# A change to a kernel

A Trainium2 kernel in raw Bass. Each change is traced through the code before it is run; then its result is given, and at the end why.

## The inputs

The reference program's inputs, by name, type and shape:

~~~text
L0_attn_hidden_states: float32 [1, 1024, 512]
L0_attn_wq: float32 [512, 512]
L0_attn_bq: float32 [512]
L0_attn_wk: float32 [512, 512]
L0_attn_bk: float32 [512]
L0_attn_wv: float32 [512, 512]
L0_attn_bv: float32 [512]
L0_attn_wl: float32 [512, 512]
L0_attn_bl: float32 [512]
L0_ffn_gate: float32 [8, 16]
L0_ffn_kernel: float32 [512, 512]
L0_ffn_bias: float32 [512]
L0_ffn_lora_A: float32 [16, 32, 512]
L0_ffn_lora_B: float32 [16, 512, 32]
L0_ffn_lora_A_shared: float32 [32, 512]
L0_ffn_lora_B_shared: float32 [512, 32]
L0_c: float32 [1, 512]
L0_wmod: float32 [512, 3072]
~~~

## The kernel

This version passes the check below. Parts that the changes do not touch are left out, as marked.

~~~python
from contextlib import ExitStack
from concourse import mybir
F32 = mybir.dt.float32
F32R = mybir.dt.float32r
ALU = mybir.AluOpType
ACT = mybir.ActivationFunctionType
AX_X = mybir.AxisListType.X
AX_XY = mybir.AxisListType.XY
P = 128
BANKS = 8
BANK = 512
EPS = 1e-5
GATE_FLOOR = 0.25
WARM = 32
def out_parts(NB, hid):
    parts = [(j, slice(0, hid)) for j in range(NB - 1)]
    return parts + [(NB - 1, slice(0, hid // 2)), (NB - 1, slice(hid // 2, hid))]
def bank_plan(NB, IC, NSH, NCT):
    def half(k, n):
        return range(k * n, (k + 1) * n)
    uses = [("h_t", i, "a") for i in half(0, IC)]
    uses += [("mod_attn", i, "v") for i in range(2)]
    uses += [("wk_t", i, "v") for i in range(IC)]
    uses += [("k", i, "a") for i in half(0, IC)]
    uses += [("wq_t", i, "v") for i in range(IC)]
    uses += [("h_t", i, "a") for i in half(1, IC)]
    uses += [("q", i, "a") for i in half(0, IC)]
    uses += [("mod_ffn", 0, "v"), ("gate_attn", 0, "v"), ("gate_ffn", 0, "v")]
    uses += [("k", i, "a") for i in half(1, IC)]
    uses += [("wv_t", i, "v") for i in range(IC)]
    uses += [("scores", s, "a") for s in half(0, NSH)]
    uses += [("q", i, "a") for i in half(1, IC)]
    uses += [("v", i, "a") for i in half(0, IC)]
    uses += [("scores", s, "a") for s in half(1, NSH)]
    uses += [("v", i, "a") for i in half(1, IC)]
    uses += [("ctx", s, "v") for s in half(0, NSH)]
    uses += [("b_t", i, "a") for i in range(IC)]
    uses += [("as_t", 0, "a"), ("bs_t", 0, "v")]
    uses += [("ctx_t", i, "v") for i in half(0, NCT)]
    uses += [("b_eff", 0, "v"), ("b_eff", 1, "v")]
    uses += [("ctx", s, "v") for s in half(1, NSH)]
    uses += [("h2_t", 0, "a")]
    uses += [("a_eff", 0, "a"), ("ctx_t", NCT, "v"), ("ctx_t", NCT + 1, "v")]
    uses += [("a_eff", 1, "a"), ("ctx_t", NCT + 2, "v"), ("ctx_t", NCT + 3, "v")]
    uses += [("h2_t", 1, "a")]
    uses += [("a_eff", i, "a") for i in range(2, IC)]
    for j in range(NB):
        if 0 < j < NB - 1:
            uses += [("h2_t", j + 1, "a")]
        uses += [("ax", j, "v"), ("out", j, "v")]
    uses += [("out", NB, "v")]
    return uses
def adaln_block(nc, x, wq, bq, wk, bk, wv, bv, gate, kern, bias, lora_a, lora_b, lora_as, lora_bs, cond, wmod, out):
    tokens, hid = x.shape[1], x.shape[2]
    lora_n, rank = lora_a.shape[0], lora_a.shape[1]
    D = 16
    H = hid // D
    NB = tokens // P
    IC = hid // P
    HALF = 2
    SLOT = 4
    NBH = NB // HALF
    SIDE = 2
    STACK = 2
    QUAD = SIDE * STACK
    HT = tokens // HALF
    NG2 = HT // (SLOT * QUAD)
    GP = SIDE * NG2
    GB = BANK // (SLOT * H)
    NSH = NG2 // GB
    NCH = NSH // 2
    CH = 2 * BANK
    RCH = CH // H
    NCT = D // 4
    SCALE = float(D) ** -0.5
    W = IC * hid
    NH = IC * HT
    XN_ACT = range(1, NBH)
    XN_DVE = NB - len(XN_ACT)
    QCOLS = SLOT * H * GP // 4
    assert NB == 8 and IC == 4 and H == 32 and gate.shape[0] == NB and lora_n * rank == hid and rank == 32
    NG = P // rank
    uses = bank_plan(NB, IC, NSH, NCT)
    parts = out_parts(NB, hid)
    use_no = {(s, i): u for u, (s, i, _) in enumerate(uses)}
    with ExitStack() as ctx:
        def sb(name, cols, dt=F32):
            return ctx.enter_context(nc.sbuf_tensor(name, [P, cols], dt))
        def sem(name):
            return ctx.enter_context(nc.semaphore(name))
        KB = 1024
        area = -(-nc.sbuf_base // 32) * 32
        sb("area", 192 * KB // 4)
        def at(name, kb, cols, dt=F32):
            return nc.alloc_sbuf_tensor_at(name, [P, cols], dt, offset=area + kb * KB)[:]
        wm_attn_r = at("wm_attn", 0, 2 * W)
# ... lines 97 to 115 left out
        wk_hi, wk_lo = at("wk_hi", 112, W, F32R), at("wk_lo", 120, W, F32R)
# ... lines 117 to 137 left out
        ones = sb("ones", P)
# ... lines 139 to 144 left out
        silu = sb("silu", 4 * IC)
# ... lines 146 to 151 left out
        rstd = sb("rstd", NB)
# ... lines 153 to 156 left out
        ps = ctx.enter_context(nc.psum_tensor("ps", [P, BANKS * BANK], F32))
        def chunked(reg):
            return reg.rearrange("p (c n) -> p c n", c=IC)
        xn = [t.rearrange("p (j n) -> p j n", j=NBH) for t in x_r]
        xr = [t.rearrange("p (j n) -> p j n", j=NBH) for t in xres_r]
        xr_ds = [t.rearrange("p (s h d) -> p d s h", s=SLOT, d=D) for t in xres_r]
        xn2 = xn2_r.rearrange("p (j n) -> p j n", j=NBH)
        wm_attn = chunked(wm_attn_r)
        wk_nat, wq_nat, wv_nat = chunked(wk_nat_r), chunked(wq_nat_r), chunked(wv_nat_r)
        sign_tmp = wm_next[0][:, 0:hid]
        k_st, q_st, v_st = [stage_k0, stage_k1], [stage_q0, stage_q1], [stage_v0, stage_v1]
        k_n = [t.rearrange("p (n c) -> p c n", c=IC) for t in k_st]
        q_n = [t.rearrange("p (n c g) -> p c n g", n=SLOT * STACK, c=IC) for t in q_st]
        k_sa = [t.rearrange("p (s a n) -> p s a n", s=SLOT, a=STACK) for t in k_st]
        q_sa = [t.rearrange("p (s a n) -> p s a n", s=SLOT, a=STACK) for t in q_st]
# ... lines 172 to 196 left out
        psum_written = sem("psum_written")
        dve_emptied = sem("dve_emptied")
        act_emptied = sem("act_emptied")
        dve_chain = sem("dve_chain")
        pool_chain = sem("pool_chain")
        cond_in = sem("cond_in")
        wm_attn_in = [sem(f"wm_attn_in{c}") for c in range(IC)]
        wm_rest_in = [sem(f"wm_rest_in{c}") for c in range(IC)]
        wm_begun = sem("wm_begun")
        wm_used = sem("wm_used")
        x_in = [sem(f"x_in{j}") for j in range(NB)]
        wk_in = [sem(f"wk_in{c}") for c in range(IC)]
        wq_in = sem("wq_in")
# ... lines 210 to 223 left out
        ident_made = sem("ident_made")
        diag_zero = sem("diag_zero")
        q2_zero = sem("q2_zero")
        w_hi_made = sem("w_hi_made")
# ... lines 228 to 247 left out
        xn_ready = sem("xn_ready")
        shift_ready = sem("shift_ready")
        xn_by_act = sem("xn_by_act")
# ... lines 251 to 262 left out
        ones_made = sem("ones_made")
        eps_made = sem("eps_made")
        def row(s, a):
            return (s % 2 * SLOT + s // 2 * STACK + a) * D
        def bank(stage, i):
            b = use_no[stage, i] % BANKS
            return ps[:, b * BANK:(b + 1) * BANK]
        def written(stage, i):
            return use_no[stage, i] + 1
        def emptied(stage, i):
            u = use_no[stage, i]
            who = uses[u][2]
            return (dve_emptied if who == "v" else act_emptied), sum(1 for w in uses[:u + 1] if w[2] == who)
        block = ctx.enter_context(nc.Block())
        @block.sync
        def _(sp):
            sp.dma_start(silu[:, 0:IC], cond[0].rearrange("(c p) -> p c", p=P),
                         allow_slow_non_contiguous=True).then_inc(cond_in, 16)
            wm = wmod.rearrange("(c p) n -> p c n", p=P)
            x_rows = x[0].rearrange("(j p) n -> p j n", p=P)
            def load_x(j):
                sp.dma_start(xn[j // NBH][:, j % NBH, :], x_rows[:, j, :]).then_inc(x_in[j], 16)
            for j in range(NBH):
                load_x(j)
            for c in range(IC):
                sp.dma_start(wm_attn[:, c, :], wm[:, c, 0:2 * hid]).then_inc(wm_attn_in[c], 16)
            for c in range(IC):
                sp.dma_start(wk_nat[:, c, :],
                             wk.rearrange("(h c d) n -> c d h n", c=IC, d=D)[c]).then_inc(wk_in[c], 16)
            for c in range(IC):
                sp.dma_start(wq_nat[:, c, :],
                             wq.rearrange("(h c d) n -> c d h n", c=IC, d=D)[c]).then_inc(wq_in, 16)
            for j in range(NBH, NB):
                load_x(j)
            def load_wm(chunks):
                for c in chunks:
                    sp.dma_start(([wm_sum] + wm_next)[c], wm[:, c, 2 * hid:6 * hid]).then_inc(wm_rest_in[c], 16)
            load_wm((0, 1))
            for n, bias_row in enumerate((bk, bq)):
                for c in range(IC):
                    sp.dma_start(b_col[:, n * IC + c:n * IC + c + 1],
                                 bias_row.rearrange("(h c d) -> c d h", c=IC, d=D)[c],
                                 allow_slow_non_contiguous=True).then_inc(b_col_in, 16)
            sp.dma_start(b_col[:, 2 * IC:3 * IC], bv.rearrange("(p c) -> p c", c=IC),
                         allow_slow_non_contiguous=True).then_inc(b_col_in, 16)
            sp.dma_start(gate_all, gate.rearrange("b n -> (b n)").partition_broadcast(P)).then_inc(gate_in, 16)
            load_wm((2, 3))
            sp.dma_start(wv_nat, wv.rearrange("(p c) n -> p c n", c=IC)).then_inc(wv_in, 16)
            sp.dma_start(bs_nat, lora_bs.rearrange("(c p) r -> p c r", p=P)).then_inc(lsh_in, 16)
            def to_diagonal(rows, dst, done):
                for s in range(SLOT):
                    for a in range(STACK):
                        sp.dma_start(dst(s, a), rows[:, s, a, :]).then_inc(done, 16)
            def k_to_diagonal(k):
                sp.wait_ge(diag_zero, SLOT * (k + 1))
                sp.wait_ge(*emptied("k", (k + 1) * IC - 1))
                to_diagonal(k_sa[k], lambda s, a: diag_s[k][row(s, a):row(s, a) + D, s, :], k_diag_in[k])
            def q_to_diagonal(k):
                sp.wait_ge(q2_zero, 2 * STACK)
                sp.wait_ge(*emptied("q", (k + 1) * IC - 1))
                to_diagonal(q_sa[k], lambda s, a: q2_a[row(s, a):row(s, a) + D, a, :], q_diag_in[k])
            def v_to_diagonal(k):
                sp.wait_ge(psum_written, written("scores", (k + 1) * NSH - 1))
                sp.wait_ge(*emptied("v", (k + 1) * IC - 1))
                for b in range(SIDE):
                    for a in range(STACK):
                        q = b * STACK + a
                        t = a * SIDE + b
                        sp.dma_start(diag_s[k][H * q:H * (q + 1), t, :], v_q[k][:, t, :]).then_inc(v_diag_in[k], 16)
# ... lines 332 to 352 left out
            def tail_rows(src):
                return src[0:rank, :].bitcast(F32).unsqueeze(1).to_broadcast([rank, NB, hid])
# ... lines 355 to 373 left out
        def _(pool):
# ... lines 375 to 380 left out
            def take_lo(k):
                for i in range(IC):
                    c = slice(i * BANK, (i + 1) * BANK)
                    pool.wait_ge(h_hi_made, k * IC + i + 1)
                    nc.gpsimd.tensor_tensor(hT_lo[k][:, c], h_full[:, c], hT_hi[k][:, c].bitcast(F32),
                                            ALU.subtract).then_inc(h_split, 1)
            def clear(k, quarters):
                for s in quarters:
                    nc.gpsimd.memset(diag_s[k][:, s, :], 0.0).then_inc(diag_zero, 1)
# ... lines 390 to 405 left out
            def shift_rows(c):
                pool.wait_ge(max_ready, c + 1)
                rows = s_rows[c // NCH][:, c % NCH]
                nc.gpsimd.tensor_tensor(rows, rows,
                                        rmax[:, c % 2 * RCH:(c % 2 + 1) * RCH].unsqueeze(2).to_broadcast([P, RCH, H]),
                                        ALU.subtract).then_inc(shifted, 1)
            def normalise_rows(c):
                pool.wait_ge(inv_ready, c + 1)
                rows = s_rows[c // NCH][:, c % NCH]
                nc.gpsimd.tensor_tensor(rows, rows,
                                        rinv[:, c % 2 * RCH:(c % 2 + 1) * RCH].unsqueeze(2).to_broadcast([P, RCH, H]),
                                        ALU.mult).then_inc(normed, 1)
            def gate_ctx(s, n):
                pool.wait_ge(*emptied("ctx", s + n - 1))
                part = ctx_q[:, :, s % NSH * GB:(s % NSH + n) * GB, :]
                nc.gpsimd.tensor_tensor(part, part,
                                        ga_col[:].unsqueeze(1).unsqueeze(1).to_broadcast([P, QUAD, n * GB, D]),
                                        ALU.mult).then_inc(ctx_gated, 1)
# ... lines 424 to 442 left out
            for j in range(NB):
                pool.wait_ge(xn_ready, XN_DVE + j + 1)
                x_j = xr[j // NBH][:, j % NBH, :]
                nc.gpsimd.tensor_tensor(x_j, x_j, bias_bc[:], ALU.add).then_inc(biased, 1)
        @block.scalar
        def _(act):
            def empty(stage, i, dst, src=None):
                act.wait_ge(psum_written, written(stage, i))
                nc.scalar.activation(dst, bank(stage, i) if src is None else src, ACT.Copy).then_inc(act_emptied, 1)
            def clear_q2(n):
                nc.scalar.activation(q2_r[:, n * CH:(n + 1) * CH], ones[:, 0:1].to_broadcast([P, CH]), ACT.Copy,
                                     scale=0.0).then_inc(q2_zero, 1)
            act.wait_ge(ones_made, 1)
            clear_q2(0)
            act.wait_ge(cond_in, 16)
            nc.scalar.activation(silu[:, IC:2 * IC], silu[:, 0:IC], ACT.Exp, scale=-1.0).then_inc(exp_c, 1)
            def take_hi(stage, i, hi):
                act.wait_ge(psum_written, written(stage, i))
                nc.scalar.activation(hi[:, i * BANK:(i + 1) * BANK], bank(stage, i), ACT.Copy).then_inc(w_hi_made, 1)
            def deviations(k, j0, j1):
                act.wait_ge(var_ready, k + 1)
                nc.scalar.activation(std[:, j0:j1], mv[:].rearrange("p (j s) -> p j s", s=2)[:, j0:j1, 1],
                                     ACT.Sqrt, bias=eps[:, 0:1]).then_inc(std_ready, 1)
            def h_t(i):
                act.wait_ge(psum_written, written("h_t", i))
                nc.scalar.activation(h_full[:, i % IC * BANK:(i % IC + 1) * BANK], bank("h_t", i), ACT.Identity,
                                     bias=modc[:, i % IC:i % IC + 1],
                                     scale=modc[:, IC + i % IC:IC + i % IC + 1]).then_inc(act_emptied, 1)
            def h_high_part(i):
                act.wait_ge(*emptied("h_t", i))
                c = slice(i % IC * BANK, (i % IC + 1) * BANK)
                nc.scalar.activation(hT_hi[i // IC][:, c], h_full[:, c], ACT.Copy).then_inc(h_hi_made, 1)
            def project(stage, i, dst, n):
                act.wait_ge(psum_written, written(stage, i))
                c = i % IC
                src = bank(stage, i)
                if stage == "q":
                    src = src.rearrange("p (n g) -> p n g", g=GP)
                nc.scalar.activation(dst[i // IC][:, c], src, ACT.Identity,
                                     bias=b_col[:, n * IC + c:n * IC + c + 1]).then_inc(act_emptied, 1)
            def project_v(i):
                act.wait_ge(psum_written, written("v", i))
                c = i % IC
                nc.scalar.activation(v_n[i // IC][:, c],
                                     bank("v", i).rearrange("p (s q g) -> p s q g", s=SLOT, q=QUAD), ACT.Identity,
                                     bias=b_col[:, 2 * IC + c:2 * IC + c + 1]).then_inc(act_emptied, 1)
# ... lines 489 to 491 left out
                clear_q2(n)
            deviations(0, 0, NBH)
            act.wait_ge(shift_ready, 1)
            for n, j in enumerate(XN_ACT):
                nc.scalar.activation(xn[0][:, j, :], xn[0][:, j, :], ACT.Identity, bias=shift[:, n:n + 1],
                                     scale=rstd[:, j:j + 1]).then_inc(xn_by_act, 1)
            act.wait_ge(*emptied("mod_attn", 0))
            h_t(0)
            h_high_part(0)
            h_t(1)
            act.wait_ge(*emptied("mod_attn", 1))
            for i in range(2, IC):
                h_t(i)
            for i in range(1, IC):
                h_high_part(i)
            clear_q2(2 * STACK - 1)
            deviations(1, NBH, NB)
            act.wait_ge(wm_rest_in[0], 16)
            nc.scalar.activation(wm_sum, wm_sum, ACT.Copy, scale=silu[:, 2 * IC:2 * IC + 1]).then_inc(wm_begun, 1)
            act.wait_ge(b_col_in, 16 * (2 * IC + 1))
            project("k", 0, k_n, 0)
# ... lines 513 to 531 left out
            def scores(c):
                for s in (2 * c, 2 * c + 1):
                    n = s % NSH
                    empty("scores", s, sreg[c // NCH][:, n * BANK:(n + 1) * BANK])
            def exp_chunk(c):
                act.wait_ge(shifted, c + 1)
                rows = s_rows[c // NCH][:, c % NCH]
                nc.scalar.activation(rows, rows, ACT.Exp, scale=SCALE).then_inc(exped, 1)
# ... lines 540 to 551 left out
            def ctx_low_part(s):
                act.wait_ge(psum_written, written("ctx", s))
                n = s % NSH
                nc.scalar.activation(ctx_w[:, :, n * GB * D:(n + 1) * GB * D],
                                     bank("ctx", s).rearrange("p (u q n) -> p u q n", u=2, q=QUAD)[:, 0],
                                     ACT.Copy, scale=half_mask[:, 0:1]).then_inc(ctx_low, 1)
            for c in range(NCH, 2 * NCH):
                scores(c)
# ... lines 560 to 592 left out
            def h2_t(j):
                act.wait_ge(psum_written, written("h2_t", j))
                if j >= NBH:
                    act.wait_ge(psum_written, written("ax", j - NBH))
                    act.wait_ge(h2_split, j - NBH + 1)
                for c in range(IC):
                    ins = nc.scalar.activation(h2F[:, j % NBH, c, :], bank("h2_t", j)[:, c * P:(c + 1) * P],
                                               ACT.Identity, bias=modc[:, 2 * IC + c:2 * IC + c + 1],
                                               scale=modc[:, 3 * IC + c:3 * IC + c + 1])
                    if j == 0 and c < IC - 1:
                        ins.then_inc(h2_begun, 1)
                ins.then_inc(act_emptied, 1)
            def h2_high_part(j):
                act.wait_ge(*emptied("h2_t", j))
                if j >= NBH:
                    act.wait_ge(psum_written, written("out", j - NBH))
                c = slice(j % NBH * hid, (j % NBH + 1) * hid)
                nc.scalar.activation(h2_hi[:, c], h2_full[:, c], ACT.Copy).then_inc(h2_hi_made, 1)
            act.wait_ge(*emptied("mod_ffn", 0))
            def take_a(i):
                act.wait_ge(psum_written, written("a_eff", i))
                src = bank("a_eff", i)[:, 0:NB * rank].rearrange("p (q r l) -> p q l r", q=2, l=NG)
                for u in range(2):
                    ins = nc.scalar.activation(a_cat[i].rearrange("p (q l) u r -> p q l u r", q=2)[:, :, :, u],
                                               src, ACT.Copy)
                ins.then_inc(act_emptied, 1)
# ... lines 619 to 625 left out
            for j in range(NB):
# ... lines 627 to 631 left out
                nc.scalar.activation(ax_parts[:, j % 2 * P:(j % 2 + 1) * P], bank("ax", j)[:, 0:P],
                                     ACT.Copy).then_inc(ax_hi_made, 1)
                if j < 2:
                    deviations(j + 4, 2 * j + 4, 2 * j + 6)
# ... lines 636 to 638 left out
        def _(dve):
            chain = [0]
            def link(ins):
                chain[0] += 1
                ins.then_inc(dve_chain, 1)
                dve.wait_ge(dve_chain, chain[0])
            mv_v = mv[:].rearrange("p (j s) -> p j s", s=2)
            dve.wait_ge(ident_made, 1)
            nc.vector.tensor_reduce(quarter_mask[:], ident[:].rearrange("p (n r) -> p n r", r=rank), AX_X, ALU.add)
            nc.vector.tensor_reduce(half_mask[:], ident[:].rearrange("p (y u h) -> p u y h", u=2, h=H), AX_XY, ALU.add)
            nc.vector.tensor_reduce(rank_mask[:], ident[:].rearrange("p (n r) -> p r n", r=rank), AX_X,
                                    ALU.add).then_inc(masks_made, 1)
            dve.wait_ge(exp_c, 1)
            link(nc.vector.tensor_scalar(silu[:, 2 * IC:3 * IC], silu[:, IC:2 * IC], 1.0, None, ALU.add))
            link(nc.vector.reciprocal(silu[:, 3 * IC:4 * IC], silu[:, 2 * IC:3 * IC]))
            link(nc.vector.tensor_tensor(silu[:, 2 * IC:3 * IC], silu[:, 0:IC], silu[:, 3 * IC:4 * IC], ALU.mult))
            def layer_norm_stats(j0, j1, x_v, arrived=None):
                for j in range(j0, j1):
                    if arrived:
                        dve.wait_ge(arrived[j], 16)
                    ins = nc.vector.bn_stats(stats[:, 6 * j:6 * j + 6], x_v[j // NBH][:, j % NBH, :])
                link(ins)
                for j in range(j0, j1):
                    ins = nc.vector.bn_aggr(mv_v[:, j, :], stats[:, 6 * j:6 * j + 6])
                ins.then_inc(var_ready, 1)
            def normalise(k, j0, j1, dst, x_v):
                dve.wait_ge(std_ready, k + 1)
                link(nc.vector.reciprocal(rstd[:, j0:j1], std[:, j0:j1]))
                for j in range(j0, j1):
                    nc.vector.scalar_tensor_tensor(out=dst(j), in0=x_v[j // NBH][:, j % NBH, :], scalar=mv_v[:, j, 0:1],
                                                   in1=rstd[:, j:j + 1].to_broadcast([P, hid]),
                                                   op0=ALU.subtract, op1=ALU.mult).then_inc(xn_ready, 1)
            weights_taken = [0]
            def take_wk(o):
                dve.wait_ge(psum_written, written("wk_t", o))
                src = bank("wk_t", o).rearrange("p (i n) -> p i n", i=IC)
                hi, lo = (t.rearrange("p (i o n) -> p o i n", i=IC, o=IC)[:, o] for t in (wk_hi, wk_lo))
                nc.vector.tensor_copy(hi, src).then_inc(w_hi_made, 1)
                weights_taken[0] += 1
                dve.wait_ge(w_hi_made, weights_taken[0])
                nc.vector.tensor_tensor(lo, src, hi.bitcast(F32), ALU.subtract).then_inc(dve_emptied, 1)
            def take_lo(stage, i, hi, lo):
                weights_taken[0] += 1
                dve.wait_ge(w_hi_made, weights_taken[0])
                c = slice(i * BANK, (i + 1) * BANK)
                nc.vector.tensor_tensor(lo[:, c], bank(stage, i), hi[:, c].bitcast(F32),
                                        ALU.subtract).then_inc(dve_emptied, 1)
            layer_norm_stats(0, NBH, xn, x_in)
            dve.wait_ge(std_ready, 1)
            link(nc.vector.reciprocal(rstd[:, 0:NBH], std[:, 0:NBH]))
            a = slice(XN_ACT[0], XN_ACT[-1] + 1)
            nc.vector.scalar_tensor_tensor(out=shift[:], in0=mv_v[:, a, 0], scalar=-1.0, in1=rstd[:, a],
                                           op0=ALU.mult, op1=ALU.mult).then_inc(shift_ready, 1)
            dve.wait_ge(wm_attn_in[0], 16)
            link(nc.vector.tensor_scalar(wm_attn[:, 0], wm_attn[:, 0], silu[:, 2 * IC:2 * IC + 1], None, ALU.mult))
            nc.vector.tensor_scalar(xn[0][:, 0, :], xn[0][:, 0, :], mv_v[:, 0, 0:1], rstd[:, 0:1],
                                    ALU.subtract, ALU.mult).then_inc(xn_ready, 1)
            for c in range(1, IC):
                dve.wait_ge(wm_attn_in[c], 16)
                for i in range(1 if c + 1 < IC else 2):
                    total, chunk = wm_attn[:, 0], wm_attn[:, c]
                    if c + 1 == IC:
                        total, chunk = (t.rearrange("p (u i n) -> p u i n", u=2, i=2)[:, :, i] for t in (total, chunk))
                    ins = nc.vector.scalar_tensor_tensor(out=total, in0=chunk,
                                                         scalar=silu[:, 2 * IC + c:2 * IC + c + 1], in1=total,
                                                         op0=ALU.mult, op1=ALU.add)
                    if c + 1 < IC:
                        link(ins)
                    else:
                        ins.then_inc(mod_summed, 1)
            for i in range(2):
                dve.wait_ge(psum_written, written("mod_attn", i))
                nc.vector.tensor_copy(modc[:, 2 * i:2 * i + 2], bank("mod_attn", i)[:, 0:2])
                nc.vector.tensor_scalar(modc[:, IC + 2 * i:IC + 2 * i + 2], bank("mod_attn", i)[:, 2:4], 1.0, None,
                                        ALU.add).then_inc(dve_emptied, 1)
            for o in range(IC):
                take_wk(o)
            layer_norm_stats(NBH, NB, xn, x_in)
            normalise(1, NBH, NB, lambda j: xn[1][:, j - NBH, :], xn)
            dve.wait_ge(gate_in, 16)
            gate_l = gate_all.rearrange("p (m l) -> p m l", l=NG)
            link(nc.vector.tensor_tensor(gate_l, gate_l, quarter_mask[:].unsqueeze(1).to_broadcast([P, NB * IC, NG]),
                                         ALU.mult))
            nc.vector.tensor_reduce(gate_col[:].rearrange("p (c b) -> p b c", c=IC),
                                    gate_all.rearrange("p (b c l) -> p b c l", c=IC, l=NG), AX_X,
                                    ALU.add).then_inc(gate_picked, 1)
            def add_modulation(c):
                dve.wait_ge(wm_rest_in[c], 16)
                nc.vector.scalar_tensor_tensor(out=wm_sum, in0=wm_next[c - 1], scalar=silu[:, 2 * IC + c:2 * IC + c + 1],
                                               in1=wm_sum, op0=ALU.mult, op1=ALU.add).then_inc(wm_used, 1)
                dve.wait_ge(wm_used, c)
            dve.wait_ge(wm_begun, 1)
# ... lines 731 to 737 left out
            nc.vector.tensor_scalar(modc[:, 3 * IC:4 * IC], bank("mod_ffn", 0)[:, IC:2 * IC], 1.0, None,
                                    ALU.add).then_inc(dve_emptied, 1)
            dve.wait_ge(masks_made, 1)
            for name, dst in (("gate_attn", ga_bc), ("gate_ffn", gb_bc)):
                dve.wait_ge(psum_written, written(name, 0))
                link(nc.vector.tensor_scalar(sign_tmp, bank(name, 0), 0.0, 2.0, ALU.is_ge, ALU.mult))
                nc.vector.scalar_tensor_tensor(out=dst[:], in0=sign_tmp, scalar=-1.0, in1=bank(name, 0),
                                               op0=ALU.add, op1=ALU.mult).then_inc(dve_emptied, 1)
                dve.wait_ge(*emptied(name, 0))
                link(nc.vector.tensor_scalar(dst[:], dst[:], GATE_FLOOR, None, ALU.max))
                ins = nc.vector.scalar_tensor_tensor(out=dst[:], in0=sign_tmp, scalar=-1.0, in1=dst[:],
# ... lines 749 to 762 left out
            def row_max(c):
                b = c % 2
                dve.wait_ge(*emptied("scores", 2 * c + 1))
                nc.vector.tensor_reduce(rmax[:, b * RCH:(b + 1) * RCH], s_rows[c // NCH][:, c % NCH], AX_X,
                                        ALU.max).then_inc(max_ready, 1)
            def row_sum(c):
                b = c % 2
                dve.wait_ge(exped, c + 1)
                link(nc.vector.tensor_reduce(rsum[:, b * RCH:(b + 1) * RCH], s_rows[c // NCH][:, c % NCH], AX_X,
                                             ALU.add))
                if c >= 2:
                    dve.wait_ge(normed, c - 1)
                nc.vector.reciprocal(rinv[:, b * RCH:(b + 1) * RCH], rsum[:, b * RCH:(b + 1) * RCH]).then_inc(inv_ready, 1)
            def turn(c):
                dve.wait_ge(normed, c + 1)
                if c % NCH:
                    dve.wait_ge(turned, c)
                k, n = c // NCH, c % NCH
                nc.vector.transpose(p_t[k][:, n * CH:(n + 1) * CH], sreg[k][:, n * CH:(n + 1) * CH]).then_inc(turned, 1)
            def ctx_high_part(s):
                dve.wait_ge(ctx_low, s + 1)
                n = s % NSH
                dst = ctx_w[:, :, n * GB * D:(n + 1) * GB * D]
                nc.vector.scalar_tensor_tensor(
                    out=dst, in0=bank("ctx", s).rearrange("p (u q n) -> p u q n", u=2, q=QUAD)[:, 1],
                    scalar=half_mask[:, 1:2], in1=dst, op0=ALU.mult, op1=ALU.add).then_inc(dve_emptied, 1)
# ... lines 789 to 807 left out
            def add_x(k, banks):
                dve.wait_ge(x_again[k], 16)
                for i in banks:
                    dve.wait_ge(psum_written, written("ctx_t", k * NCT + i))
                    dst = xr_ds[k][:, 4 * i:4 * i + 4]
                    nc.vector.tensor_tensor(dst, bank("ctx_t", k * NCT + i).rearrange("p (d s h) -> p d s h", d=4, h=H),
                                            dst, ALU.add).then_inc(dve_emptied, 1)
            def split_h2(j):
                c = slice(j % NBH * hid, (j % NBH + 1) * hid)
                dve.wait_ge(h2_hi_made, j + 1)
                nc.vector.tensor_tensor(h2_lo[:, c], h2_full[:, c], h2_hi[:, c].bitcast(F32),
                                        ALU.subtract).then_inc(h2_split, 1)
            def to_xn2(j):
                return xn2[:, j % NBH, :]
# ... lines 822 to 841 left out
            for j in range(NB):
                dve.wait_ge(ax_hi_made, j + 1)
                hi, lo = (slice((2 * n + j % 2) * P, (2 * n + j % 2 + 1) * P) for n in range(2))
                nc.vector.tensor_tensor(ax_parts[:, lo], bank("ax", j)[:, 0:P], ax_parts[:, hi].bitcast(F32),
                                        ALU.subtract).then_inc(dve_emptied, 1)
                if j == 1:
                    layer_norm_stats(6, 8, xr)
# ... lines 849 to 854 left out
                for n, (_, cols) in enumerate(parts):
                    if parts[n][0] == j:
# ... lines 857 to 859 left out
                        nc.vector.tensor_tensor(part, bank("out", n)[:, 0:cols.stop - cols.start], gb_bc[:, cols],
                                                ALU.mult).then_inc(out_gated, 1)
                        dve.wait_ge(out_gated, n + 1)
                        nc.vector.tensor_tensor(dst, part, dst, ALU.add).then_inc(dve_emptied, 1)
        @block.tensor
        def _(pe):
            def take(stage, i):
                u = use_no[stage, i]
                if u >= BANKS:
                    pe.wait_ge(*emptied(*uses[u - BANKS][0:2]))
                return bank(stage, i)
            def gate_rows(stage, o0):
                nc.tensor.matmul(take(stage, 0), ones[:], wm_sum[:, o0:o0 + hid],
                                 start=True, stop=True).then_inc(psum_written, 1)
            def transposes(stage, i, blocks):
                dst = take(stage, i)
                for n, src in enumerate(blocks):
                    k, m = src.shape[0], src.shape[1]
                    ins = nc.tensor.transpose(dst[0:m, n * k:(n + 1) * k], src, ident[0:k, 0:k])
                ins.then_inc(psum_written, 1)
            def weight_t(stage, w_nat, chunks):
                for i in chunks:
                    transposes(stage, i, [w_nat[:, c, i * P:(i + 1) * P] for c in range(IC)])
            def split_product(dst, a_hi, a_lo, b_hi, b_lo, start, stop):
                nc.tensor.matmul(dst, a_hi, b_lo, start=start, stop=False)
                nc.tensor.matmul(dst, a_lo, b_hi, start=False, stop=False)
                return nc.tensor.matmul(dst, a_hi, b_hi, start=False, stop=stop)
            def project_part(dst, k, o, c, w_hi, w_lo):
                t = slice(c * BANK, (c + 1) * BANK)
                w = slice(c * hid + o * P, c * hid + (o + 1) * P)
                return split_product(dst, w_hi[:, w], w_lo[:, w], hT_hi[k][:, t], hT_lo[k][:, t], c == 0, c == IC - 1)
            def project(stage, i, w_hi, w_lo):
                dst = take(stage, i)
                for c in range(IC):
                    ins = project_part(dst, i // IC, i % IC, c, w_hi, w_lo)
                ins.then_inc(psum_written, 1)
            def h_t(k):
                for i in range(IC):
                    transposes("h_t", k * IC + i, [xn[k][:, j, i * P:(i + 1) * P] for j in range(NBH)])
            pe.wait_ge(ones_made, 1)
            for n in range(WARM):
                nc.tensor.matmul(bank("wk_t", 1)[:, 0:P], ones[:], ones[:], start=True, stop=True)
            pe.wait_ge(ident_made, 1)
            pe.wait_ge(xn_ready, NBH - len(XN_ACT))
            pe.wait_ge(xn_by_act, len(XN_ACT))
            h_t(0)
            for n in range(WARM // 3):
                nc.tensor.matmul(bank("wk_t", 1)[:, 0:P], ones[:], ones[:], start=True, stop=True)
            for i in range(2):
                pe.wait_ge(mod_summed, i + 1)
                dst = take("mod_attn", i)
                for n in range(IC):
                    o0 = (n // 2 * IC + 2 * i + n % 2) * P
                    ins = nc.tensor.matmul(dst[:, n:n + 1], wm_attn[:, 0, o0:o0 + P], ones[:, 0:1],
                                           start=True, stop=True)
                ins.then_inc(psum_written, 1)
            for o in range(IC):
                pe.wait_ge(wk_in[o], 16)
                transposes("wk_t", o, [wk_nat[:, o, i * P:(i + 1) * P] for i in range(IC)])
            for c in range(IC):
                pe.wait_ge(h_split, c + 1)
                for o in range(IC):
                    if c == 0:
                        pe.wait_ge(*emptied("wk_t", o))
                    ins = project_part(take("k", o) if c == 0 else bank("k", o), 0, o, c, wk_hi, wk_lo)
                    if c == IC - 1:
                        ins.then_inc(psum_written, 1)
            pe.wait_ge(wq_in, 16 * IC)
            weight_t("wq_t", wq_nat, range(IC))
            pe.wait_ge(xn_ready, XN_DVE)
            h_t(1)
            for i in range(IC):
                dst = take("q", i)
                for c in range(IC):
                    if i == 0:
                        pe.wait_ge(*emptied("wq_t", c))
                    ins = project_part(dst, 0, i, c, wq_hi, wq_lo)
                ins.then_inc(psum_written, 1)
# ... lines 938 to 950 left out
            def scores(k):
                pe.wait_ge(k_diag_in[k], 16 * SLOT * STACK)
                pe.wait_ge(q_diag_in[k], 16 * SLOT * STACK)
                for s in range(NSH):
                    dst = take("scores", k * NSH + s)
                    for n in range(GB):
                        for side in range(SIDE):
                            g = side * NG2 + s * GB + n
                            r = slice(side * STACK * H, (side + 1) * STACK * H)
                            ins = nc.tensor.matmul(dst[r, n * P:(n + 1) * P].rearrange("p (e c) -> p e c", c=IC),
                                                   q2_g[:, g], diag_k[k][:, g], start=True, stop=True)
                    ins.then_inc(psum_written, 1)
# ... lines 963 to 976 left out
            for i in range(IC, 2 * IC):
                project("q", i, wq_hi, wq_lo)
            pe.wait_ge(*emptied("wv_t", IC - 1))
            for i in range(IC):
                project("v", i, wv_hi, wv_lo)
# ... lines 982 to 984 left out
            def ctx_t(k, banks):
                pe.wait_ge(ctx_gated, (k + 1) * NSH // 2)
                for i in banks:
                    transposes("ctx_t", k * NCT + i, [ctx_c[:, d] for d in range(4 * i, 4 * i + 4)])
# ... lines 989 to 1004 left out
            def a_eff(chunks):
                for i in chunks:
                    dst = take("a_eff", i)
                    for c in range(IC):
                        ins = nc.tensor.matmul(dst[:, 0:NB * rank], la_nat[:, c, i * P:(i + 1) * P], gmix[:, c, :],
                                               start=(c == 0), stop=(c == IC - 1))
                    ins.then_inc(psum_written, 1)
            def h2_t(j):
                pe.wait_ge(xn_ready, XN_DVE + j + 1)
                transposes("h2_t", j, [xn2[:, j % NBH, c * P:(c + 1) * P] for c in range(IC)])
# ... lines 1015 to 1057 left out
_INS = ["L0_attn_hidden_states", "L0_attn_wq", "L0_attn_bq", "L0_attn_wk", "L0_attn_bk", "L0_attn_wv", "L0_attn_bv",
        "L0_ffn_gate", "L0_ffn_kernel", "L0_ffn_bias", "L0_ffn_lora_A", "L0_ffn_lora_B", "L0_ffn_lora_A_shared",
        "L0_ffn_lora_B_shared", "L0_c", "L0_wmod"]
_OUTS = [((1, 1024, 512), "float32")]
def kernel(**inputs):
# ... lines 1063 to 1068 left out
    for name in _INS:
        a = _np.ascontiguousarray(inputs[name])
        arrays[f"in_{name}_dram"] = a
        args.append(nc.dram_tensor(f"in_{name}_dram", a.shape, _mybir.dt.from_np(a.dtype), kind="ExternalInput").ap())
    for i, (shape, dtype) in enumerate(_OUTS):
        dt = _mybir.dt.from_np(_np.dtype(dtype))
        args.append(nc.dram_tensor(f"out_{i}_dram", shape, dt, kind="ExternalOutput").ap())
# ... lines 1076 to 1079 left out
~~~

## The check

Each version is built for the chip and then run in the instruction-level simulator with its race detector on. The run must end, and the outputs must be finite and agree with the reference within bounds. A version can fail by a data race, a semaphore race, a deadlock, NaN or inf, wrong values, a read of memory that it has not written, or a refusal by the build. The simulator fills memory that was never written with NaN and refuses most reads of bytes that still belong to an earlier tile. The race detector takes semaphore waits and drains, with what follows from them, as order. Queue order serves between TensorE's matmuls and transposes, except in the row-tile case below; on another engine it does not order a compute instruction's write after an earlier compute instruction's read, whatever the distance. It also counts as data races, when nothing orders them, two engines on one PSUM bank and 32-partition quadrant, reads included; two matmuls from different row tiles of one tiling mode into one bank and quadrant; and two Pool instructions in which different Q7 cores both read or both write the same 16 partitions, the cores being counted from each operand's start partition. A wait on an engine's compute instruction covers its earlier compute instructions. Most reads of SBUF or PSUM bytes last written under another tensor's name are refused, padding included.

## Change 1, to the kernel above

~~~diff
--- before.py
+++ after.py
@@ -18,9 +18,8 @@
 def bank_plan(NB, IC, NSH, NCT):
     def half(k, n):
         return range(k * n, (k + 1) * n)
-    uses = [("h_t", i, "a") for i in half(0, IC)]
-    uses += [("mod_attn", i, "v") for i in range(2)]
-    uses += [("wk_t", i, "v") for i in range(IC)]
+    uses = [("mod_attn", 0, "v"), ("h_t", 0, "a"), ("h_t", 1, "a"), ("wk_t", 0, "v"), ("wk_t", 1, "v")]
+    uses += [("h_t", 2, "a"), ("h_t", 3, "a"), ("wk_t", 2, "v"), ("wk_t", 3, "v"), ("mod_attn", 1, "v")]
     uses += [("k", i, "a") for i in half(0, IC)]
     uses += [("wq_t", i, "v") for i in range(IC)]
     uses += [("h_t", i, "a") for i in half(1, IC)]
@@ -162,6 +161,7 @@
         xr_ds = [t.rearrange("p (s h d) -> p d s h", s=SLOT, d=D) for t in xres_r]
         xn2 = xn2_r.rearrange("p (j n) -> p j n", j=NBH)
         wm_attn = chunked(wm_attn_r)
+        wm_attn_i = wm_attn_r.rearrange("p (c u i n) -> p c u i n", c=IC, u=2, i=2)
         wk_nat, wq_nat, wv_nat = chunked(wk_nat_r), chunked(wq_nat_r), chunked(wv_nat_r)
         sign_tmp = wm_next[0][:, 0:hid]
         k_st, q_st, v_st = [stage_k0, stage_k1], [stage_q0, stage_q1], [stage_v0, stage_v1]
@@ -200,7 +200,7 @@
         dve_chain = sem("dve_chain")
         pool_chain = sem("pool_chain")
         cond_in = sem("cond_in")
-        wm_attn_in = [sem(f"wm_attn_in{c}") for c in range(IC)]
+        wm_attn_in = [sem(f"wm_attn_in{c}") for c in range(2 * IC)]
         wm_rest_in = [sem(f"wm_rest_in{c}") for c in range(IC)]
         wm_begun = sem("wm_begun")
         wm_used = sem("wm_used")
@@ -273,6 +273,8 @@
             u = use_no[stage, i]
             who = uses[u][2]
             return (dve_emptied if who == "v" else act_emptied), sum(1 for w in uses[:u + 1] if w[2] == who)
+        def wk_parts(o):
+            return [t.rearrange("p (i o n) -> p o i n", i=IC, o=IC)[:, o] for t in (wk_hi, wk_lo)]
         block = ctx.enter_context(nc.Block())
         @block.sync
         def _(sp):
@@ -284,11 +286,18 @@
                 sp.dma_start(xn[j // NBH][:, j % NBH, :], x_rows[:, j, :]).then_inc(x_in[j], 16)
             for j in range(NBH):
                 load_x(j)
-            for c in range(IC):
-                sp.dma_start(wm_attn[:, c, :], wm[:, c, 0:2 * hid]).then_inc(wm_attn_in[c], 16)
-            for c in range(IC):
+            def load_wm_attn(i):
+                for c in range(IC):
+                    sp.dma_start(wm_attn_i[:, c, :, i], wm[:, c, 0:2 * hid].rearrange("p (u i n) -> p u i n", u=2, i=2)[:, :, i]
+                                 ).then_inc(wm_attn_in[i * IC + c], 16)
+            def load_wk(c):
                 sp.dma_start(wk_nat[:, c, :],
                              wk.rearrange("(h c d) n -> c d h n", c=IC, d=D)[c]).then_inc(wk_in[c], 16)
+            load_wm_attn(0)
+            for c in range(IC - 1):
+                load_wk(c)
+            load_wm_attn(1)
+            load_wk(IC - 1)
             for c in range(IC):
                 sp.dma_start(wq_nat[:, c, :],
                              wq.rearrange("(h c d) n -> c d h n", c=IC, d=D)[c]).then_inc(wq_in, 16)
@@ -495,14 +504,19 @@
             for n, j in enumerate(XN_ACT):
                 nc.scalar.activation(xn[0][:, j, :], xn[0][:, j, :], ACT.Identity, bias=shift[:, n:n + 1],
                                      scale=rstd[:, j:j + 1]).then_inc(xn_by_act, 1)
+            def wk_high_part(o):
+                act.wait_ge(psum_written, written("wk_t", o))
+                nc.scalar.activation(wk_parts(o)[0], bank("wk_t", o).rearrange("p (i n) -> p i n", i=IC),
+                                     ACT.Copy).then_inc(w_hi_made, 1)
             act.wait_ge(*emptied("mod_attn", 0))
-            h_t(0)
-            h_high_part(0)
-            h_t(1)
+            for i in range(2):
+                h_t(i)
+                h_high_part(i)
+            for o in range(2, IC):
+                wk_high_part(o)
             act.wait_ge(*emptied("mod_attn", 1))
             for i in range(2, IC):
                 h_t(i)
-            for i in range(1, IC):
                 h_high_part(i)
             clear_q2(2 * STACK - 1)
             deviations(1, NBH, NB)
@@ -669,14 +683,10 @@
                                                    in1=rstd[:, j:j + 1].to_broadcast([P, hid]),
                                                    op0=ALU.subtract, op1=ALU.mult).then_inc(xn_ready, 1)
             weights_taken = [0]
-            def take_wk(o):
-                dve.wait_ge(psum_written, written("wk_t", o))
-                src = bank("wk_t", o).rearrange("p (i n) -> p i n", i=IC)
-                hi, lo = (t.rearrange("p (i o n) -> p o i n", i=IC, o=IC)[:, o] for t in (wk_hi, wk_lo))
-                nc.vector.tensor_copy(hi, src).then_inc(w_hi_made, 1)
-                weights_taken[0] += 1
-                dve.wait_ge(w_hi_made, weights_taken[0])
-                nc.vector.tensor_tensor(lo, src, hi.bitcast(F32), ALU.subtract).then_inc(dve_emptied, 1)
+            def wk_low_part(o):
+                hi, lo = wk_parts(o)
+                nc.vector.tensor_tensor(lo, bank("wk_t", o).rearrange("p (i n) -> p i n", i=IC), hi.bitcast(F32),
+                                        ALU.subtract).then_inc(dve_emptied, 1)
             def take_lo(stage, i, hi, lo):
                 weights_taken[0] += 1
                 dve.wait_ge(w_hi_made, weights_taken[0])
@@ -689,30 +699,44 @@
             a = slice(XN_ACT[0], XN_ACT[-1] + 1)
             nc.vector.scalar_tensor_tensor(out=shift[:], in0=mv_v[:, a, 0], scalar=-1.0, in1=rstd[:, a],
                                            op0=ALU.mult, op1=ALU.mult).then_inc(shift_ready, 1)
-            dve.wait_ge(wm_attn_in[0], 16)
-            link(nc.vector.tensor_scalar(wm_attn[:, 0], wm_attn[:, 0], silu[:, 2 * IC:2 * IC + 1], None, ALU.mult))
-            nc.vector.tensor_scalar(xn[0][:, 0, :], xn[0][:, 0, :], mv_v[:, 0, 0:1], rstd[:, 0:1],
-                                    ALU.subtract, ALU.mult).then_inc(xn_ready, 1)
-            for c in range(1, IC):
-                dve.wait_ge(wm_attn_in[c], 16)
-                for i in range(1 if c + 1 < IC else 2):
-                    total, chunk = wm_attn[:, 0], wm_attn[:, c]
-                    if c + 1 == IC:
-                        total, chunk = (t.rearrange("p (u i n) -> p u i n", u=2, i=2)[:, :, i] for t in (total, chunk))
-                    ins = nc.vector.scalar_tensor_tensor(out=total, in0=chunk,
-                                                         scalar=silu[:, 2 * IC + c:2 * IC + c + 1], in1=total,
-                                                         op0=ALU.mult, op1=ALU.add)
+            def sum_modulation(i, chunks):
+                for c in chunks:
+                    dve.wait_ge(wm_attn_in[i * IC + c], 16)
+                    total, weight = wm_attn_i[:, 0, :, i], silu[:, 2 * IC + c:2 * IC + c + 1]
+                    if c == 0:
+                        ins = nc.vector.scalar_tensor_tensor(out=total, in0=total, scalar=weight, op0=ALU.mult,
+                                                             in1=ones[:, 0:1].unsqueeze(1).to_broadcast([P, 2, hid // 2]),
+                                                             op1=ALU.mult)
+                    else:
+                        ins = nc.vector.scalar_tensor_tensor(out=total, in0=wm_attn_i[:, c, :, i], scalar=weight, in1=total,
+                                                             op0=ALU.mult, op1=ALU.add)
                     if c + 1 < IC:
                         link(ins)
                     else:
                         ins.then_inc(mod_summed, 1)
-            for i in range(2):
+            sum_modulation(0, [0])
+            nc.vector.tensor_scalar(xn[0][:, 0, :], xn[0][:, 0, :], mv_v[:, 0, 0:1], rstd[:, 0:1],
+                                    ALU.subtract, ALU.mult).then_inc(xn_ready, 1)
+            sum_modulation(0, range(1, IC))
+            def take_modulation(i):
                 dve.wait_ge(psum_written, written("mod_attn", i))
                 nc.vector.tensor_copy(modc[:, 2 * i:2 * i + 2], bank("mod_attn", i)[:, 0:2])
                 nc.vector.tensor_scalar(modc[:, IC + 2 * i:IC + 2 * i + 2], bank("mod_attn", i)[:, 2:4], 1.0, None,
                                         ALU.add).then_inc(dve_emptied, 1)
-            for o in range(IC):
-                take_wk(o)
+            take_modulation(0)
+            for o in range(2):
+                dve.wait_ge(psum_written, written("wk_t", o))
+                link(nc.vector.tensor_copy(wk_parts(o)[0], bank("wk_t", o).rearrange("p (i n) -> p i n", i=IC)))
+                wk_low_part(o)
+            sum_modulation(1, range(2))
+            weights_taken[0] += 1
+            dve.wait_ge(w_hi_made, weights_taken[0])
+            wk_low_part(2)
+            sum_modulation(1, range(2, IC))
+            weights_taken[0] += 1
+            dve.wait_ge(w_hi_made, weights_taken[0])
+            wk_low_part(3)
+            take_modulation(1)
             layer_norm_stats(NBH, NB, xn, x_in)
             normalise(1, NBH, NB, lambda j: xn[1][:, j - NBH, :], xn)
             dve.wait_ge(gate_in, 16)
@@ -893,19 +917,10 @@
                 for c in range(IC):
                     ins = project_part(dst, i // IC, i % IC, c, w_hi, w_lo)
                 ins.then_inc(psum_written, 1)
-            def h_t(k):
-                for i in range(IC):
+            def h_t(k, chunks):
+                for i in chunks:
                     transposes("h_t", k * IC + i, [xn[k][:, j, i * P:(i + 1) * P] for j in range(NBH)])
-            pe.wait_ge(ones_made, 1)
-            for n in range(WARM):
-                nc.tensor.matmul(bank("wk_t", 1)[:, 0:P], ones[:], ones[:], start=True, stop=True)
-            pe.wait_ge(ident_made, 1)
-            pe.wait_ge(xn_ready, NBH - len(XN_ACT))
-            pe.wait_ge(xn_by_act, len(XN_ACT))
-            h_t(0)
-            for n in range(WARM // 3):
-                nc.tensor.matmul(bank("wk_t", 1)[:, 0:P], ones[:], ones[:], start=True, stop=True)
-            for i in range(2):
+            def modulation(i):
                 pe.wait_ge(mod_summed, i + 1)
                 dst = take("mod_attn", i)
                 for n in range(IC):
@@ -913,21 +928,44 @@
                     ins = nc.tensor.matmul(dst[:, n:n + 1], wm_attn[:, 0, o0:o0 + P], ones[:, 0:1],
                                            start=True, stop=True)
                 ins.then_inc(psum_written, 1)
-            for o in range(IC):
+            def wk_t(o):
                 pe.wait_ge(wk_in[o], 16)
                 transposes("wk_t", o, [wk_nat[:, o, i * P:(i + 1) * P] for i in range(IC)])
-            for c in range(IC):
+            def k_part(o, c):
                 pe.wait_ge(h_split, c + 1)
+                if c == 0:
+                    pe.wait_ge(*emptied("wk_t", o))
+                ins = project_part(take("k", o) if c == 0 else bank("k", o), 0, o, c, wk_hi, wk_lo)
+                if c == IC - 1:
+                    ins.then_inc(psum_written, 1)
+            pe.wait_ge(ones_made, 1)
+            for n in range(WARM):
+                nc.tensor.matmul(bank("wk_t", 1)[:, 0:P], ones[:], ones[:], start=True, stop=True)
+            pe.wait_ge(ident_made, 1)
+            modulation(0)
+            pe.wait_ge(xn_ready, NBH - len(XN_ACT))
+            pe.wait_ge(xn_by_act, len(XN_ACT))
+            h_t(0, range(2))
+            wk_t(0)
+            wk_t(1)
+            h_t(0, range(2, IC))
+            wk_t(2)
+            for o in range(IC - 1):
+                k_part(o, 0)
+            wk_t(IC - 1)
+            k_part(0, 1)
+            modulation(1)
+            k_part(1, 1)
+            k_part(2, 1)
+            k_part(IC - 1, 0)
+            k_part(IC - 1, 1)
+            for c in range(2, IC):
                 for o in range(IC):
-                    if c == 0:
-                        pe.wait_ge(*emptied("wk_t", o))
-                    ins = project_part(take("k", o) if c == 0 else bank("k", o), 0, o, c, wk_hi, wk_lo)
-                    if c == IC - 1:
-                        ins.then_inc(psum_written, 1)
+                    k_part(o, c)
             pe.wait_ge(wq_in, 16 * IC)
             weight_t("wq_t", wq_nat, range(IC))
             pe.wait_ge(xn_ready, XN_DVE)
-            h_t(1)
+            h_t(1, range(IC))
             for i in range(IC):
                 dst = take("q", i)
                 for c in range(IC):
~~~

### Trace

1. The diff in order.
 - `bank_plan`: the first ten uses are reordered.
 - `wm_attn_i`: a view of the 16 KB at `wm_attn`.
 - `wm_attn_in`: 8 semaphores instead of 4.
 - `wk_parts`: views of `wk_hi` and `wk_lo`.
 - SP: eight half-chunk loads of `wm_attn`, with three `wk` loads between the halves.
 - ACT: `wk_high_part` for o = 2, 3, and `h_high_part` moved next to `h_t`.
 - DVE: `take_wk` split, `sum_modulation` per half, `take_modulation` per half.
 - PE: `modulation(0)` first, `wk_t`, `h_t` and `k_part` interleaved, second warm loop removed.

2. Bank numbers. Uses 0 to 9 are mod_attn0, h_t0, h_t1, wk_t0, wk_t1, h_t2, h_t3, wk_t2, wk_t3, mod_attn1. k0..k3 are uses 10..13 and wq_t0..3 are 14..17. The old list also had ten uses before k, so banks from k onward are unchanged. PE signals in this order: `modulation(0)` 1, h_t 2 and 3, wk_t 4 and 5, h_t 6 and 7, wk_t2 8, wk_t3 9, `modulation(1)` 10. k parts signal only at c = 3, giving 11..14. Each `written()` matches.

3. Emptied counts. The "v" uses are mod_attn0 1, wk_t0 2, wk_t1 3, wk_t2 4, wk_t3 5, mod_attn1 6. DVE runs `take_modulation(0)`, low parts 0, 1, 2, 3, `take_modulation(1)`: the same order. ACT runs h_t 0..3 as 1..4, then k0. This also matches.

4. Is each reused bank free? wk_t3 (use 8, bank 0) waits for dve_emptied 1. mod_attn1 (bank 1) waits for h_t0, act_emptied 1. k0 (bank 2) waits for act 2, k1 (bank 3) for dve 2, k2 (bank 4) for dve 3, k3 (bank 5) for act 3. wq_t0..3 take banks 6, 7, 0, 1, after h_t3, wk_t2, wk_t3 and mod_attn1. The warm matmuls now write bank 4, which wk_t1 overwrites on the same engine; queue order serves there, all being full-array matmuls.

5. Does interleaving harm accumulation? `start` clears one bank's bits, as the Trainium skill states for PSUM. k0..k3 sit in banks 2..5, while wk_t3 goes to bank 0 and mod_attn1 to bank 1. Each k bank gets c = 0 first (k3 through `k_part(IC - 1, 0)`), then 1, 2, 3. No foreign start falls inside a group.

6. Can the engines lock? PE reaches `k_part(0, 0)` needing h_split 1, act 2 and dve 2. ACT gives h_t0, high 0, h_t1, high 1 after dve 1 only. `k_part(2, 0)` needs dve 4, so DVE must pass `sum_modulation(1, range(2))` (DMAs only) and w_hi_made 1. That is ACT's `wk_high_part(2)`, which needs psum_written 8, already issued. PE then does wk_t3. ACT's `wk_high_part(3)` needs 9, and DVE finishes the half-1 sum before waiting for w_hi_made 2. `k_part(0, 1)` needs h_split 2, from high 1, done. `modulation(1)` needs mod_summed 2, which DVE raises without wk_t3. DVE's `take_modulation(1)` needs 10, then ACT passes dve 6 and runs h_t2, high 2, h_t3, high 3. `k_part(3, 0)` needs act 3 and dve 5: reachable, since `modulation(1)` precedes it. c = 2 and c = 3 need h_split 3 and 4. No cycle appears.

7. Is w_hi_made consistent? Before, four DVE increments came first; now only ACT's two do, and `weights_taken` stands at 2. `take_lo` then waits for 3 upward against ACT's `take_hi`. Parts 0 and 1 use `link`, so the low part reads a completed high part. Any absolute count in unprinted lines cannot be seen.

8. Who orders PE's reads of `wk_hi` parts 2 and 3, written by ACT? DVE waits for w_hi_made before its low part, and PE waits for that low part through dve_emptied 4 or 5. Part o occupies columns i*512 + o*128, so ACT and DVE writes are disjoint. In PSUM, ACT reads bank 7 then DVE does after the wait; bank 0 likewise for wk_t3.

9. The half sums. 1024 columns split as u 2, i 2, n 256, so half 0 is 0..255 and 512..767. `modulation(0)` reads o0 = 0, 128, 512, 640, each 128 wide: exactly half 0. Half 1 reads 256, 384, 768, 896. DVE may therefore update half 1 while PE reads half 0. Both DMA sides are [128, 2, 256]. Semaphores i*4 + c run 0..7, one DMA each, waited at 16. In-place steps are linked for c = 0, 1, 2, and c = 3 signals mod_summed.

10. The new operand `ones[:, 0:1].unsqueeze(1).to_broadcast([P, 2, hid // 2])` is [128, 2, 256], fp32 in SBUF, a stride-0 `in1` of the kind `normalise` already has. Is DVE ordered after the writer of `ones`? DVE has no direct wait. ACT waits for ones_made before the Exp that raises exp_c, and DVE waits for exp_c before this read, so order follows. All operands start at partition 0. Multiplying by 1.0 leaves the product as wanted.

11. modc. `take_modulation(0)` writes columns 0, 1, 4, 5, read by h_t0 and h_t1. `take_modulation(1)` writes 2, 3, 6, 7, read by h_t2 and h_t3 after dve 6. An h_t1 still reading overlaps nothing. Each `h_high_part(i)` waits for its own `emptied`, and Pool takes h_hi_made 1..4 in order.

12. Reuse of space. `wk_hi` (112 to 120 KB) is now first written after psum_written 4, before h_t2 and h_t3 finish reading `xn[0]` and before the second `wm_attn` half is used. `wm_attn` occupies 0 to 16 KB, so it is clear of 112 KB. The offsets of `x_r`, `hT_hi` and the later overlays of `wm_attn` are left out, as are the waits before them. The printed k stage writes wait for psum_written 11 or more, which still covers `modulation(1)`.

13. Weighing: counts, banks, waits and halves agree on every printed path. The riskiest new access is DVE's read of `ones`, closed by `act.wait_ge(ones_made, 1)` ahead of the exp_c increment and `dve.wait_ge(exp_c, 1)`. The residual doubt is an unprinted overlay whose wait relied on mod_attn1 preceding wk_t, or on h_t 0..3 preceding wk_t0. The forecast is a pass.

Verdict before the run: it passes the check (chance of passing: 83 in 100).

### Result

The version passed the check. It also gave the right result on a Trainium2 chip.

## Why change 1 passed

A near version failed with a semaphore race:

~~~text
SemaphoreRace: DVE (I-731) waits for semaphore $106 wm_attn_in0 >= 16, which can be met by SP (I-110) (incremented it to 16) and also by SP (I-117) (incremented it to 32): on hardware the wait may pass after either.
~~~

From that version to this one:

~~~diff
--- before.py
+++ after.py
@@ -201,5 +201,5 @@
         pool_chain = sem("pool_chain")
         cond_in = sem("cond_in")
-        wm_attn_in = [sem(f"wm_attn_in{c}") for c in range(IC)]
+        wm_attn_in = [sem(f"wm_attn_in{c}") for c in range(2 * IC)]
         wm_rest_in = [sem(f"wm_rest_in{c}") for c in range(IC)]
         wm_begun = sem("wm_begun")
@@ -290,5 +290,5 @@
                 for c in range(IC):
                     sp.dma_start(wm_attn_i[:, c, :, i], wm[:, c, 0:2 * hid].rearrange("p (u i n) -> p u i n", u=2, i=2)[:, :, i]
-                                 ).then_inc(wm_attn_in[c], 16)
+                                 ).then_inc(wm_attn_in[i * IC + c], 16)
             def load_wk(c):
                 sp.dma_start(wk_nat[:, c, :],
@@ -702,5 +702,5 @@
             def sum_modulation(i, chunks):
                 for c in chunks:
-                    dve.wait_ge(wm_attn_in[c], 16 * (i + 1))
+                    dve.wait_ge(wm_attn_in[i * IC + c], 16)
                     total, weight = wm_attn_i[:, 0, :, i], silu[:, 2 * IC + c:2 * IC + c + 1]
                     if c == 0:
~~~

The easiest place to break is the arrival of `wm_attn`, now loaded as two half-chunks for each `c`. SP issues both without waiting for DVE, so both can be in flight together. The line that keeps it right is `.then_inc(wm_attn_in[i * IC + c], 16)`, with `range(2 * IC)` semaphores and `dve.wait_ge(wm_attn_in[i * IC + c], 16)`. Each of the eight semaphores gets one DMA and is waited at its full count.

The near version used `wm_attn_in[c]` for both halves and waited for `16 * (i + 1)`. Its message names `wm_attn_in0 >= 16`, which I-110 can meet and also I-117. The ids lie seven apart, which fits the four DMAs of `load_wm_attn(0)` and the three `load_wk` between the two halves of `c` = 0.

The rule behind the message: an increment that a wait did not count must be ordered after the wait, or after the increments that the wait counted; here the second half's increment is ordered after neither. The Trainium skill's page on DMA bandwidth and descriptors gives the chip's reason. The SDMA engines finish independently, so early completions of a later DMA can fill the count while the earlier one has not fully landed. DVE could then scale stale columns of half 0.

The other risks close in code: the `uses` order matches the order of signals and emptyings, and the halves that `modulation(i)` reads are disjoint.

The trace in hindsight. The forecast was right. Step 9 decided the point that the near version isolates: "Semaphores i*4 + c run 0..7, one DMA each, waited at 16". It stated the count without naming the hazard of sharing, and step 13 called the read of `ones` the riskiest access instead.

Recounted: uses 0 to 9 and k at 10..13, banks 2..5 for k, dve_emptied 1..6, w_hi_made 1 and 2, halves 0, 128, 512, 640 and 256, 384, 768, 896.

Step 12 rested partly on left-out offsets and waits, and step 7 left unprinted absolute counts open. The pass settles both for the checker, and the chip gave the right result.

To carry over. When a change splits one load into several DMAs, count the DMAs that increment each semaphore and check, for a wait that does not count them all, whether a later one's increment is ordered after that wait or after the increments which that wait counted; if it is ordered after neither, add such an order, give each its own semaphore waited at its full count, or wait for the total, as this kernel does with `wq_in`.
